# Stacked attention layers with normalisation over batches of small graphs

A Trainium2 kernel in raw Bass, and a series of changes to it. Each change is traced through the code, then its result is given.

Each `rows_pass` and `heads_pass` gives every engine its own program, and semaphore counts alone order them. A rows trip covers two groups of 512 rows and two layers, so it has four slots, with `a = s % 2` choosing the buffers and `s // 2` the layer. In `rows_pass` the PE fills PSUM banks, the scalar and vector engines evacuate them, Pool makes masks, powers and low parts, and the sync queue moves groups in and out. Weights pass through two `stage` buffers: the vector engine rounds the "hi" part into `whi`, Pool subtracts it into `wlo`, and `w_ready` counts finished weights. Four further semaphores, `v_ready`, `pow_done`, `ab_done` and `z0_done`, carry each slot's normalisation between the engines.

## The inputs

The reference program's inputs, by name, type and shape:

~~~text
x: float32 [128, 64, 384]
adj: float32 [128, 64, 64]
L0_gnn_Wl: float32 [2, 384, 384]
L0_gnn_bl: float32 [2, 384]
L0_gnn_Ws: float32 [2, 384, 384]
L0_gnn_bs: float32 [2, 384]
L0_gnn_Wr: float32 [2, 384, 384]
L0_gnn_br: float32 [2, 384]
L0_gnn_ln_w: float32 [2, 384]
L0_gnn_ln_b: float32 [2, 384]
L1_gnn_W_left: float32 [2, 384, 384]
L1_gnn_W_right: float32 [2, 384, 384]
L1_gnn_W_lin: float32 [2, 384, 384]
L1_gnn_b_lin: float32 [2, 384]
L1_gnn_ln_a: float32 [2, 384]
L1_gnn_ln_b: float32 [2, 384]
L2_gnn_Wq: float32 [384, 384]
L2_gnn_Wk: float32 [384, 384]
L2_gnn_Wv: float32 [384, 384]
L2_gnn_bv: float32 [384]
L2_gnn_Wo: float32 [384, 384]
L2_gnn_bo: float32 [384]
L3_gnn_Wq: float32 [384, 384]
L3_gnn_bq: float32 [384]
L3_gnn_Wk: float32 [384, 384]
L3_gnn_bk: float32 [384]
L3_gnn_Wv: float32 [384, 384]
L3_gnn_bv: float32 [384]
L3_gnn_beta: float32 []
~~~

## The kernel

This version passes the check below. Parts that the changes do not touch are left out, as marked.

~~~python
from contextlib import ExitStack
import concourse.bass as bass
from concourse import mybir
F32 = mybir.dt.float32
F32R = mybir.dt.float32r
ALU = mybir.AluOpType
ACT = mybir.ActivationFunctionType
AX = mybir.AxisListType
P = 128
S = 64
D = 384
KC = D // P
T = 4
R = T * P
GRAPHS = R // S
H = 12
HD = D // H
HP = P // HD
PAIRS = H // 2
DEN = D
DV = D + 1
RING = 3
SLOTS = 9
LATE_SLOTS = 7
SLOT = [0, 1, 2, 3, 4, 5, 6, 7, 8, 0, 1, 2, 3, 4, 5, 6, 0, 1, 2]
LOADED_BY = [9, 15, 19, 19]
class Steps:
    def __init__(self, eng, sem, per_body):
        self.eng, self.sem, self.per_body = eng, sem, per_body
    def begin(self, i):
        self.base, self.k = i * self.per_body, 0
    def mark(self, ins):
        self.k += 1
        ins.then_inc(self.sem, 1)
        return self.base + self.k
    def after(self, ins):
        self.eng.wait_ge(self.sem, self.mark(ins))
# ... lines 38 to 41 left out
def count(value):
    return max(value, 0) if isinstance(value, int) else value
def in_turns(eng, turns, body):
    body(0, turns == 1)
    if turns > 2:
        with eng.Fori(1, turns - 1) as i:
            body(i, False)
    if turns > 1:
        body(turns - 1, True)
def split_weights(sh, eng, part, first, end):
    for k in range(first, end):
        if part == "hi":
            eng.wait_ge(sh.w_in[k % 2], 16 * (k // 2 + 1))
            eng.tensor_copy(sh.whi[SLOT[k]][:, :, :], sh.stage[k % 2][:, :, :]).then_inc(sh.whi_done, 1)
        else:
            eng.wait_ge(sh.whi_done, k + 1)
            eng.tensor_tensor(sh.wlo[SLOT[k]][:, :, :], sh.stage[k % 2][:, :, :], sh.whi[SLOT[k]][:, :, :],
                              ALU.subtract).then_inc(sh.w_ready, 1)
def load_weights(sh, sync, first, end):
    for k in range(first, end):
        if k >= 2:
            sync.wait_ge(sh.w_ready, k - 1)
        sync.dma_start(sh.stage[k % 2][:, :, :], sh.w_dram[k]).then_inc(sh.w_in[k % 2], 16)
def rows_pass(nc, sh, groups, layer, first_weight, x_in, x_out, adj_d, adjt_d, vec_d):
# ... lines 66 to 68 left out
    GAIN, SHIFT = nvec - 2, nvec - 1
    NPROJ = 12 if soft else 4
    NROW = 8 if soft else 4
# ... lines 72 to 74 left out
    at_start = 3 if soft else 0
    def weights_of_slot(i, s):
        if not (isinstance(i, int) and i == 0):
            return 0, 0
        first = weight_from + at_start + 2 * s
        return min(first, weight_end), min(first + 2, weight_end)
    with ExitStack() as ctx:
        tag = f"l{layer}_"
        def sb(name, shape, dt=F32):
            return ctx.enter_context(nc.sbuf_tensor(tag + name, shape, dt))
        def sem(name):
            return ctx.enter_context(nc.semaphore(tag + name))
# ... lines 87 to 89 left out
        RW = R + S if soft else R
# ... lines 91 to 112 left out
        aggr = sb("aggr", [P, T, 2])
        fstats = sb("fstats", [P, T, 6])
        faggr = sb("faggr", [P, T, 2])
        ring = [ctx.enter_context(nc.psum_tensor(f"{tag}ring{k}", [P, 512], F32)) for k in range(RING)]
        scores = [ctx.enter_context(nc.psum_tensor(f"{tag}scores{k}", [P, 512], F32)) for k in range(2)]
        cbank = [ctx.enter_context(nc.psum_tensor(f"{tag}ctx{k}", [P, 512], F32)) for k in range(2)]
        DIAG = small[:, 11, :]
        NMX, ZS, DENS, REC, VAR, RSTD, AA, BB = (small[:, k, :] for k in range(8))
        FV, FR, FB = (small[:, k, :] for k in range(8, 11))
        vec_in = sem("vec_in")
        x_loaded = [sem(f"x_loaded{a}") for a in "ab"]
        adj_loaded = [sem(f"adj_loaded{a}") for a in "ab"]
        stored = [sem(f"stored{a}") for a in "ab"]
        cleared = sem("cleared")
        t_done = sem("t_done")
        ab_done = sem("ab_done")
        fb_done = sem("fb_done")
        f_done = sem("f_done")
        hi_done = sem("hi_done")
# ... lines 132 to 153 left out
        x_used = sem("x_used")
        y_done = sem("y_done")
        dve_steps = sem("dve_steps")
        final_steps = sem("final_steps")
        pool_steps = sem("pool_steps")
        block = ctx.enter_context(nc.Block())
        @block.sync
        def _(sync):
            def load(i, a, g):
                sync.dma_start(x[a][:, :, :], x_in[g]).then_inc(x_loaded[a], 16)
                for b in range(2):
                    half = slice(S * b, S * b + S)
                    sync.dma_start(adjt[a][half, :, :], adjt_d[g] if soft else adjt_d[b][g]).then_inc(adj_loaded[a], 16)
                    if not soft:
                        sync.dma_start(adjn[a][half, :, :], adj_d[b][g]).then_inc(adj_loaded[a], 16)
            load(0, 0, 0)
            load_weights(sh, sync, weight_from, min(weight_from + 2, weight_end))
            load(0, 1, 1)
            for l in range(2):
                for k in range(nvec):
                    sync.dma_start(vec[:, l, k, :], vec_d[l][k]).then_inc(vec_in, 16)
            load_weights(sh, sync, weight_from + 2, weight_end)
            def body(i, last):
                for a in range(2):
                    if not last:
                        sync.wait_ge(d_done, 4 * i + 3 + a)
                        sync.wait_ge(mask_done, 2 * i + a + 1)
                        sync.wait_ge(x_used, 2 * i + a + 1)
                        load(i + 1, a, 2 * i + 2 + a)
                    sync.wait_ge(y_done, 2 * i + a + 1)
                    sync.dma_start(x_out[2 * i + a], z[a][:, :, :]).then_inc(stored[a], 16)
            in_turns(sync, iters, body)
# ... lines 186 to 188 left out
        def _(pe):
            def transposes(n, a, src_x, i, freed=None, first=0):
# ... lines 191 to 195 left out
                for c in range(KC):
                    if freed is not None:
                        pe.wait_ge(freed, first + c + 1)
                    for t in range(T):
                        mm = nc.tensor.transpose(ring[c][:, t * P:(t + 1) * P], src[:, t, c * P:(c + 1) * P], sh.ident[:, :])
                    mm.then_inc(t_done, 1)
            def values(n, w0, count, bank, free):
# ... lines 203 to 214 left out
            def context(n):
                pe.wait_ge(d_done, n + 1)
                pe.wait_ge(v_evac, NROW * (n + 1))
                for t in range(T):
                    pe.wait_ge(c_evac, T * n + max(t - 1, 0))
                    for b in range(2 if soft else 1):
                        out = slice(S * b, S * b + S) if soft else slice(0, P)
# ... lines 222 to 225 left out
            def slot_soft(n, i, s, a, last):
                pe.wait_ge(f_done, KC * (n + 1))
                pe.wait_ge(e_done, n)
                for t in range(T):
                    for c in range(KC):
                        for b in range(2):
                            graph = slice((2 * t + b) * S, (2 * t + b + 1) * S)
                            mm = nc.tensor.matmul(scores[0][S * b:S * b + S, t * S:(t + 1) * S], hf[:, c, graph],
                                                  hf[:, c, graph], start=(c == 0), stop=(c == KC - 1))
                mm.then_inc(u_done, 1)
                pe.wait_ge(hi_done, KC * (n + 1))
                def free(k):
                    j = k - RING
                    if T <= j < 2 * T:
                        pe.wait_ge(vd_evac, T * n + j - T + 1)
                    elif j >= 0:
                        pe.wait_ge(v_evac, NROW * n + (j if j < T else j - T) + 1)
                w0 = first_weight + 3 * (s // 2)
                values(n, w0, range(NPROJ - 4), lambda k: ring[k % RING], free)
                pe.wait_ge(e_done, n + 1)
                pe.wait_ge(d_done, n)
                for t in range(T):
                    mm = nc.tensor.transpose(scores[1][:, t * P:(t + 1) * P], e[:, t, :, :].rearrange("p b j -> p (b j)"),
                                             sh.ident[:, :])
                mm.then_inc(et_done, 1)
                values(n, w0, range(NPROJ - 4, NPROJ), lambda k: ring[k % RING], free)
                if not (last and s == 3):
                    transposes(n + 1, 1 - a, s in (0, 3), i + (s == 3), v_evac, NROW * (n + 1) - RING)
                context(n)
            def slot_masked(n, i, s, a, last):
                w0 = first_weight + 3 * (s // 2)
                pe.wait_ge(hi_done, KC * (n + 1))
                for k in range(2 * KC):
                    w, m = SLOT[w0 + k // KC], k % KC
                    if k >= RING:
                        pe.wait_ge(ml_evac, 2 * KC * n + k - RING + 1)
                    terms = [(hh, ww, c) for hh, ww in ((hhi, sh.whi[w]), (hhi, sh.wlo[w]), (hlo, sh.whi[w]))
                             for c in range(KC)]
# ... lines 264 to 269 left out
                def free(k):
                    pe.wait_ge(c_evac, T * n)
                    if k >= 2:
                        pe.wait_ge(v_evac, NROW * n + k - 1)
                values(n, w0 + 2, range(0, 2), lambda k: cbank[k % 2], free)
                pe.wait_ge(ml_evac, 2 * KC * (n + 1))
                pe.wait_ge(d_done, n)
# ... lines 277 to 284 left out
                mm.then_inc(u_done, 1)
                values(n, w0 + 2, range(2, 4), lambda k: cbank[k % 2], free)
                if not (last and s == 3):
                    transposes(n + 1, 1 - a, s in (0, 3), i + (s == 3))
                context(n)
            pe.wait_ge(sh.const_in, sh.const_count)
            transposes(0, 0, True, 0)
            def body(i, last):
                for s in range(4):
                    n = 4 * i + s
                    if s in (0, 2):
                        pe.wait_ge(sh.w_ready, first_weight + 3 * (s // 2 + 1))
                    (slot_soft if soft else slot_masked)(n, i, s, s % 2, last)
            in_turns(pe, iters, body)
        @block.scalar
        def _(act):
            def chunks(n, from_x):
                for c in range(KC):
                    act.wait_ge(t_done, KC * n + c + 1)
                    act.wait_ge(u_done, n)
                    act.wait_ge(hi_done, count(KC * (n - 1) + c + 1))
                    act.wait_ge(lo_done, count(KC * (n - 1) + c + 1))
                    func = ACT.Copy if from_x else ACT.Relu
                    if soft:
                        nc.scalar.activation(hf[:, c, R:RW], ring[c][:, 0:S], func)
                    nc.scalar.activation(hf[:, c, 0:R], ring[c][:, :], func).then_inc(f_done, 1)
                    if soft:
                        act.wait_ge(v_done, NPROJ * n)
                        nc.scalar.activation(hhi[:, c, R:RW], ring[c][:, 0:S], func)
                        nc.scalar.activation(hhi[:, c, 0:R], ring[c][:, :], func).then_inc(hi_done, 1)
            def apply(n, a, i, s):
                act.wait_ge(ab_done, n + 1)
                if s < 2:
                    act.wait_ge(stored[a], 16 * i)
                for t in range(T):
                    ins = nc.scalar.activation(z[a][:, t, :], craw[:, t, 0:D], ACT.Identity, scale=AA[:, t:t + 1],
                                               bias=BB[:, t:t + 1])
                ins.then_inc(z0_done, 1)
            def final_apply(g, a):
                act.wait_ge(fb_done, g + 1)
                for t in range(T):
                    ins = nc.scalar.activation(z[a][:, t, :], z[a][:, t, :], ACT.Identity, scale=FR[:, t:t + 1],
                                               bias=FB[:, t:t + 1])
                ins.then_inc(y_done, 1)
            def context_out(n):
                for t in range(T):
                    act.wait_ge(c_done, T * n + t + 1)
                    act.wait_ge(z0_done, n)
                    nc.scalar.activation(craw[:, t, :], cbank[t % 2][:, 0:DV], ACT.Copy).then_inc(c_evac, 1)
            def body(i, last):
                for s in range(4):
                    n, a = 4 * i + s, s % 2
                    if soft:
                        act.wait_ge(mx_done, n + 1)
                        act.wait_ge(et_done, n)
                        act.wait_ge(v_ready, n)
                        for t in range(T):
                            nc.scalar.activation(e[:, t, 1, :], scores[0][:, t * S:(t + 1) * S], ACT.Exp,
                                                 bias=NMX[:, t:t + 1], scale=scale)
                            ins = nc.scalar.activation(e[:, t, 0, :], scores[0][:, t * S:(t + 1) * S], ACT.Exp,
                                                       bias=NMX[:, t:t + 1], scale=scale, accum_out=ZS[:, t:t + 1])
                        ins.then_inc(e_done, 1)
                        for t in range(T):
                            act.wait_ge(v_done, NPROJ * n + T + t + 1)
                            act.wait_ge(c_evac, T * n)
                            nc.scalar.activation(vdiag[:, t, 0:D], ring[(T + t) % RING][:, 0:D], ACT.Copy)\
                                .then_inc(vd_evac, 1)
                    else:
                        for k in range(2 * KC):
                            act.wait_ge(ml_done, 2 * KC * n + k + 1)
                            act.wait_ge(u_done, n)
                            nc.scalar.activation(mt[:, k // KC, k % KC, :], ring[k % RING][:, :], ACT.Copy)\
                                .then_inc(ml_evac, 1)
                        act.wait_ge(mx_done, n + 1)
                        nc.scalar.activation(e[:, :, :], ut[:, 0, :, :], ACT.Exp, scale=scale).then_inc(e_done, 1)
                    if not (last and s == 3):
                        chunks(n + 1, s in (0, 3))
                    if soft:
                        if s == 3:
                            final_apply(2 * i, 0)
                        elif s == 0 and not (isinstance(i, int) and i == 0):
                            final_apply(2 * i - 1, 1)
                        apply(n, a, i, s)
                    else:
                        context_out(n)
            chunks(0, True)
            in_turns(act, iters, body)
            if soft:
                final_apply(groups - 1, 1)
        @block.vector
        def _(dve):
            steps = Steps(dve, dve_steps, 4 * (8 if soft else 9))
            mx_step = Steps(dve, mx_steps, 1)
            fsteps = Steps(dve, final_steps, T + 1)
            def high_parts(n):
                for c in range(KC):
# ... lines 381 to 383 left out
                    nc.vector.tensor_copy(hhi[:, c, :], hf[:, c, :]).then_inc(hi_done, 1)
            def values_out(n, l, ks, bank):
                for k in ks:
                    dve.wait_ge(v_done, NPROJ * n + k + 1)
                    dve.wait_ge(c_done, T * n)
                    t, bias = k % T, vec[:, l, k // T, :]
                    if not soft:
                        parts = [(val[:, t, 0:D], slice(0, P))]
                    else:
                        first = 2 * t + (k >= 2 * T)
                        parts = [(val[S * b:S * b + S, (first + b) % GRAPHS, 0:D], slice(S * b, S * b + S)) for b in range(2)]
                    for out, half in parts:
                        ins = nc.vector.tensor_tensor(out, bank(k)[half, 0:D], bias[half, :], ALU.add)
                    ins.then_inc(v_evac, 1)
# ... lines 398 to 419 left out
            def normalise(n, last):
# ... lines 421 to 443 left out
                ins.then_inc(ab_done, 1)
            def apply(a, n, i, s):
                dve.wait_ge(ab_done, n + 1)
                if s < 2:
                    dve.wait_ge(stored[a], 16 * i)
                for t in range(T):
                    ins = nc.vector.tensor_scalar(z[a][:, t, :], craw[:, t, 0:D], AA[:, t:t + 1], BB[:, t:t + 1],
                                                  ALU.mult, ALU.add)
                ins.then_inc(z0_done, 1)
# ... lines 453 to 470 left out
            def final_apply(n, g, a):
                dve.wait_ge(fpow_done, g + 1)
                nc.vector.scalar_tensor_tensor(FB, faggr[:, :, 0], -1.0, FR, ALU.mult, ALU.mult).then_inc(fb_done, 1)
                fsteps.end()
                if soft:
                    return
                dve.wait_ge(fb_done, g + 1)
                for t in range(T):
                    ins = nc.vector.tensor_scalar(z[a][:, t, :], z[a][:, t, :], FR[:, t:t + 1], FB[:, t:t + 1],
                                                  ALU.mult, ALU.add)
                ins.then_inc(y_done, 1)
            FINAL = (final_sum, final_stats, final_apply)
            def final_step(k, i, s):
                if s == 3:
                    FINAL[k](4 * i + 2, 2 * i, 0)
                elif s == 0 and not (isinstance(i, int) and i == 0):
                    FINAL[k](4 * i - 1, 2 * i - 1, 1)
            if soft:
                nc.vector.memset(vdiag[:, :, DEN:DEN + 1], 1.0)
            else:
                nc.vector.memset(dt_[:, :, :], 0.0)
            nc.vector.memset(val[:, :, DEN:DEN + 1], 1.0).then_inc(cleared, 1)
            dve.wait_ge(cleared, 1)
            split_weights(sh, dve, "hi", weight_from, weight_from + at_start)
            if soft:
                maxima(0)
            else:
                high_parts(0)
            dve.wait_ge(vec_in, 16 * 2 * nvec)
            def body(i, last):
                steps.begin(i)
                for s in range(4):
                    n, l, a = 4 * i + s, s // 2, s % 2
                    if soft:
                        values_out(n, l, range(0, 3), lambda k: ring[k % RING])
                        split_weights(sh, dve, "hi", *weights_of_slot(i, s))
                        values_out(n, l, [3], lambda k: ring[k % RING])
                        final_step(0, i, s)
                        values_out(n, l, [8], lambda k: ring[k % RING])
                        final_step(1, i, s)
                        dve.wait_ge(et_done, n + 1)
                        dve.wait_ge(mask_done, 2 * i + a + 1)
                        dve.wait_ge(c_done, T * n)
                        steps.after(nc.vector.tensor_tensor(ediag[:, :, :], e[:, :, 0, :], dmask[a][:, :, :], ALU.mult))
                        steps.after(nc.vector.tensor_reduce(DIAG, ediag[:, :, :], AX.X, ALU.add))
                        values_out(n, l, [9], lambda k: ring[k % RING])
                        nc.vector.tensor_tensor(dt_[:, :, :].rearrange("p g i -> p (g i)"), scores[1][:, :],
                                                mask[a][:, :, :].rearrange("p g i -> p (g i)"), ALU.mult)\
                            .then_inc(d_done, 1)
                        values_out(n, l, [10, 11], lambda k: ring[k % RING])
                        final_step(2, i, s)
                    else:
                        split_weights(sh, dve, "hi", *weights_of_slot(i, s))
                        final_step(0, i, s)
                        final_step(1, i, s)
                        values_out(n, l, range(0, 2), lambda k: cbank[k % 2])
                        final_step(2, i, s)
                        dve.wait_ge(u_done, n + 1)
                        dve.wait_ge(mask_done, 2 * i + a + 1)
                        dve.wait_ge(e_done, n)
                        steps.after(nc.vector.tensor_tensor(ut[:, :, :, :].rearrange("p w t i -> p (w t i)"), scores[0][:, :],
                                                            mask[a][:, :, :, :].rearrange("p w t i -> p (w t i)"),
                                                            ALU.mult))
                        nc.vector.tensor_tensor(ut[:, 0, :, :], ut[:, 0, :, :], ut[:, 1, :, :], ALU.add).then_inc(mx_done, 1)
                        values_out(n, l, range(2, 4), lambda k: cbank[k % 2])
                        dve.wait_ge(e_done, n + 1)
                        dve.wait_ge(c_done, T * n)
                        for b in range(2):
                            half = slice(S * b, S * b + S)
                            ins = nc.vector.tensor_tensor(dt_[half, :, :].rearrange("p (t b) i -> p t b i", b=2)[:, :, b, :],
                                                          e[half, :, :], adjt[a][half, :, :], ALU.mult)
                        ins.then_inc(d_done, 1)
                        if not (last and s == 3):
                            high_parts(n + 1)
                    normalise(n, last and s == 3)
                    if not soft:
                        apply(a, n, i, s)
                steps.end()
            in_turns(dve, iters, body)
            for step in FINAL:
                step(4 * iters - 1, groups - 1, 1)
        @block.gpsimd
        def _(pool):
            steps = Steps(pool, pool_steps, 4 * T + (4 if soft else 0))
            def low_parts(n):
                for c in range(KC):
                    pool.wait_ge(hi_done, KC * n + c + 1)
                    pool.wait_ge(v_done, NPROJ * n)
                    nc.gpsimd.tensor_tensor(hlo[:, c, :], hf[:, c, :], hhi[:, c, :], ALU.subtract).then_inc(lo_done, 1)
            def tri(k):
                return sh.tri[:, k:k + 1, :].broadcast_to([P, T, S])
            def final_power(g):
                pool.wait_ge(fv_ready, g + 1)
                nc.gpsimd.tensor_tensor(FR, FV, sh.power[:, 0, :], ALU.pow).then_inc(fpow_done, 1)
            def masks(i, a):
                g = 2 * i + a
                pool.wait_ge(adj_loaded[a], (32 if soft else 64) * (i + 1))
                if soft:
                    pool.wait_ge(d_done, 4 * i)
                    def by_tile(ap):
                        return ap.rearrange("p (t b) i -> p t (b i)", b=2)
                    steps.after(nc.gpsimd.tensor_tensor(by_tile(mask[a][:, :, :]), by_tile(adjt[a][:, :, :]),
                                                        sh.sides[:, :, :].rearrange("p b i -> p (b i)").unsqueeze(1)
                                                        .broadcast_to([P, T, 2 * S]), ALU.mult))
                    for b in range(2):
                        half = slice(S * b, S * b + S)
                        ins = nc.gpsimd.tensor_tensor(dmask[a][half, :, :], by_tile(adjt[a][half, :, :])[:, :, S * b:S * b + S],
                                                      tri(1)[half], ALU.mult)
                        if b == 0:
                            steps.after(ins)
                else:
                    pool.wait_ge(mx_done, 4 * i)
                    nc.gpsimd.tensor_tensor(mask[a][:, 0, :, :], adjt[a][:, :, :], tri(3), ALU.mult)
                    ins = nc.gpsimd.tensor_tensor(mask[a][:, 1, :, :], adjn[a][:, :, :], tri(2), ALU.mult)
                ins.then_inc(mask_done, 1)
                pool.wait_ge(mask_done, g + 1)
            pool.wait_ge(sh.const_in, sh.const_count)
            split_weights(sh, pool, "lo", weight_from, weight_from + at_start)
            low_parts(0)
            pool.wait_ge(vec_in, 16 * 2 * nvec)
            def body(i, last):
                steps.begin(i)
                for s in range(4):
                    n, l, a = 4 * i + s, s // 2, s % 2
                    if l == 0:
                        masks(i, a)
                    if s == 3:
                        final_power(2 * i)
                    elif s == 0 and not (isinstance(i, int) and i == 0):
                        final_power(2 * i - 1)
                    if soft:
                        pool.wait_ge(vd_evac, T * (n + 1))
                        nc.gpsimd.tensor_tensor(vdiag[:, :, 0:D], vdiag[:, :, 0:D],
                                                vec[:, l:l + 1, 1, :].broadcast_to([P, T, D]), ALU.add).then_inc(vd_done, 1)
                    split_weights(sh, pool, "lo", *weights_of_slot(i, s))
                    if not (last and s == 3):
                        low_parts(n + 1)
                    pool.wait_ge(v_ready, n + 1)
                    nc.gpsimd.tensor_tensor(RSTD, VAR, sh.power[:, 0 if soft else 1, :], ALU.pow).then_inc(pow_done, 1)
                    pool.wait_ge(z0_done, n + 1)
                    for t in range(T):
                        steps.after(nc.gpsimd.tensor_tensor(z[a][:, t, :], z[a][:, t, :], vec[:, l, GAIN, :], ALU.mult))
                        nc.gpsimd.tensor_tensor(z[a][:, t, :], z[a][:, t, :], vec[:, l, SHIFT, :], ALU.add).then_inc(z_done, 1)
                steps.end()
            in_turns(pool, iters, body)
            final_power(groups - 1)
def heads_pass(nc, sh, groups, layer, first_weight, x_in, x_out, adj_d, rowvec_d, colvec_d, beta_d):
    iters = groups // 2
    project = layer == 2
    nrow = 2 if project else 1
    scale = float(D) ** -0.5 if project else float(HD) ** -0.5
    weight_from, weight_end = LOADED_BY[layer - 1], LOADED_BY[layer]
    WQ, WK, WV, WO = range(first_weight, first_weight + 4)
    UNITS = KC * T // 2
    HO = HD + 1
    with ExitStack() as ctx:
        tag = f"l{layer}_"
        def sb(name, shape, dt=F32):
            return ctx.enter_context(nc.sbuf_tensor(tag + name, shape, dt))
        def sem(name):
            return ctx.enter_context(nc.semaphore(tag + name))
        def bank(name):
            return ctx.enter_context(nc.psum_tensor(tag + name, [P, 512], F32))
# ... lines 634 to 665 left out
        FV, FR, FB = (small[:, k, :] for k in range(3))
# ... lines 667 to 714 left out
        def _(sync):
            def load(a, g):
                sync.dma_start(x[a][:, :, :], x_in[g]).then_inc(x_loaded[a], 16)
                for b in range(2):
                    sync.dma_start(adjp[a][S * b:S * b + S, :, :], adj_d[b][g]).then_inc(adj_loaded[a], 16)
            load(0, 0)
            for k in range(nrow):
                sync.dma_start(rowvec[:, k, :], rowvec_d[k]).then_inc(vec_in, 16)
            if not project:
                for k in range(2):
                    sync.dma_start(colvec[:, k, :], colvec_d[k], allow_slow_non_contiguous=True).then_inc(vec_in, 16)
                sync.dma_start(beta[:, :], beta_d).then_inc(vec_in, 16)
            load(1, 1)
            load_weights(sh, sync, weight_from, weight_end)
            def store(n, a):
                sync.wait_ge(y_done, n + 1)
                sync.dma_start(x_out[n], z[a][:, :, :]).then_inc(stored[a], 16)
            def body(n, i, a, first, last):
                if not first:
                    store(n - 1, 1 - a)
                if not (isinstance(i, int) and i == iters - 1):
                    sync.wait_ge(s_evac, UNITS * (n + 1))
                    sync.wait_ge(x_used, n + 1)
                    load(a, n + 2)
# ... lines 739 to 744 left out
        def _(pe):
# ... lines 746 to 760 left out
            def queries_keys(n, ks):
                for k in ks:
# ... lines 763 to 777 left out
                    mm.then_inc(qk_done, 1)
            def row_major(hi, lo, w, out):
                return products(out, [(hh(c), ww[:, c, :])
                                      for hh, ww in ((hi, sh.whi[w]), (hi, sh.wlo[w]), (lo, sh.whi[w]))
# ... lines 782 to 821 left out
            def outputs(n, t):
                pe.wait_ge(pt_evac, 2 * (T * n + t + 1))
                pe.wait_ge(n_done, T * n + max(t - 1, 0))
                for b in range(2):
                    rows = slice(S * b, S * b + S)
# ... lines 827 to 838 left out
            def results(n, ts, last):
                if isinstance(n, int) and n == 0:
                    pe.wait_ge(sh.w_ready, WO + 1)
                for t in ts:
                    if t >= 2:
# ... lines 844 to 848 left out
                    row_major(lambda c: ohi[:, t, c, :], lambda c: olo[:, t, c, :], SLOT[WO], ring[t % 2][:, 0:D])\
                        .then_inc(w_done, 1)
            pe.wait_ge(sh.w_ready, WV + 1)
            rows_transposed(0, 0, 0, range(KC))
            queries_keys(0, range(2 * KC))
            def body(n, i, a, first, last):
                pe.wait_ge(qk_evac, 2 * KC * (n + 1))
                pe.wait_ge(kd_evac, KC * (n + 1))
                if project and not first:
                    outputs_transposed(n - 1, range(0, 3))
                chunk_scores(n, 0)
                if project and not first:
                    outputs_transposed(n - 1, [3])
                values(n, range(0, 2))
                chunk_scores(n, 1)
                for t in range(2):
                    values(n, [t + 2])
                    sides(n, [t])
                if not last:
                    rows_transposed(n + 1, i + a, 1 - a, range(0, 2))
                chunk_scores(n, 2)
                sides(n, range(2, 4))
                if project and not first:
                    results(n - 1, range(0, 2), False)
                if not last:
                    rows_transposed(n + 1, i + a, 1 - a, [2])
                if project and not first:
                    results(n - 1, range(2, T), False)
                if not last:
                    queries_keys(n + 1, range(2 * KC - 1))
                probs_transposed(n, 0)
                if not last:
                    queries_keys(n + 1, [2 * KC - 1])
                for t in range(1, T):
                    probs_transposed(n, t)
                    outputs(n, t - 1)
                outputs(n, T - 1)
# ... lines 886 to 891 left out
        def _(act):
            def high_parts(n, cs):
                for c in cs:
                    act.wait_ge(t_done, KC * n + c + 1)
                    act.wait_ge(v_done, T * n)
                    nc.scalar.activation(hhi[:, c, :], row_banks[c][:, :], ACT.Copy).then_inc(hi_done, 1)
# ... lines 898 to 934 left out
            if not project:
                act.wait_ge(vec_in, vecs)
            high_parts(0, range(KC))
            queries_keys(0, range(2 * KC))
            def body(n, i, a, first, last):
                if project and not first:
                    outputs_high(n - 1)
                exponentials(n, range(0, 2))
                sides(n, range(0, 2))
                exponentials(n, range(2, 4))
                if not last:
                    high_parts(n + 1, range(0, 2))
                sides(n, range(2, 4))
                if not last:
                    high_parts(n + 1, [2])
                    queries_keys(n + 1, [0])
                exponentials(n, [4])
                if not last:
                    queries_keys(n + 1, [1])
                exponentials(n, [5])
                if not last:
                    queries_keys(n + 1, range(2, 2 * KC - 1))
                for t in range(T):
                    for half in range(2):
                        act.wait_ge(pt_done, 2 * (T * n + t) + half + 1)
                        act.wait_ge(o_done, T * n + max(t - 1, 0))
                        nc.scalar.activation(probt[t % 2][:, PAIRS // 2 * half:PAIRS // 2 * (half + 1), :]
                                             .rearrange("p m i -> p (m i)"), pt[half][:, 0:PAIRS // 2 * P], ACT.Copy)\
                            .then_inc(pt_evac, 1)
                    if t == 0 and not last:
                        queries_keys(n + 1, [2 * KC - 1])
# ... lines 966 to 969 left out
        def _(dve):
# ... lines 971 to 973 left out
            def low_parts(n, cs):
                for c in cs:
                    dve.wait_ge(hi_done, KC * n + c + 1)
                    dve.wait_ge(v_done, T * n)
                    nc.vector.tensor_tensor(hlo[:, c, :], row_banks[c][:, :], hhi[:, c, :], ALU.subtract).then_inc(lo_done, 1)
# ... lines 979 to 997 left out
            def keys_out(n, ks):
                for k in ks:
                    dve.wait_ge(qk_done, 2 * KC * n + k + 1)
                    dve.wait_ge(s_done, KC * n)
                    for part, out, src in key_parts(k, range(HP // 2, HP)):
                        if project:
                            ins = nc.vector.tensor_copy(out, src)
                        else:
                            ins = nc.vector.tensor_scalar(out, src, colvec[part, 1, k - KC:k - KC + 1], None, ALU.add)
                    ins.then_inc(kd_evac, 1)
            def values_out(n, ts):
                bias = rowvec[:, 0, :].rearrange("p (m q f) -> p m q f", q=2, f=HD)
                for t in ts:
                    dve.wait_ge(v_done, T * n + t + 1)
                    dve.wait_ge(side_done, count(T * n + t - 1))
                    dve.wait_ge(o_done, T * n)
                    src = ring[t % 2][:, 0:D].rearrange("p (m q f) -> p m q f", q=2, f=HD)
                    for b in range(2):
                        half = slice(S * b, S * b + S)
                        nc.vector.tensor_tensor(vside[half, t % 2, :, :], src[half, :, 1 - b, :], bias[half, :, 1 - b, :],
                                                ALU.add)
                        ins = nc.vector.tensor_tensor(val[half, 2 * t + b, :, b, 0:HD], src[half, :, b, :],
                                                      bias[half, :, b, :], ALU.add)
                    ins.then_inc(v_evac, 1)
# ... lines 1022 to 1053 left out
            def results_out(n, a, ts):
                dve.wait_ge(x_used, n + 1)
                for t in ts:
                    dve.wait_ge(w_done, T * n + t + 1)
                    nc.vector.tensor_tensor(z[a][:, t, :], ring[t % 2][:, 0:D], z[a][:, t, :], ALU.add).then_inc(w_evac, 1)
            def final_stats(n, a):
                fsteps.begin(n)
# ... lines 1061 to 1072 left out
            def final_apply(n, a):
                dve.wait_ge(fpow_done, n + 1)
                fsteps.after(nc.vector.scalar_tensor_tensor(FB, aggr[:, :, 0], -1.0, FR, ALU.mult, ALU.mult))
                for t in range(T):
                    ins = nc.vector.tensor_scalar(z[a][:, t, :], z[a][:, t, :], FR[:, t:t + 1], FB[:, t:t + 1],
                                                  ALU.mult, ALU.add)
                ins.then_inc(y_done, 1)
                fsteps.end()
            nc.vector.memset(keys[:, :, :, :, :], 0.0)
# ... lines 1082 to 1087 left out
            low_parts(0, range(KC))
            dve.wait_ge(vec_in, vecs)
            additive_mask(0, 0)
            keys_out(0, range(KC, 2 * KC))
            def body(n, i, a, first, last):
                steps.begin(n)
                if project and not first:
                    outputs_low(n - 1, range(0, 3))
                maxima(n, a, [0])
                if project and not first:
                    outputs_low(n - 1, [3])
                maxima(n, a, [1])
                values_out(n, range(0, 2))
                maxima(n, a, range(2, 4))
                values_out(n, range(2, 4))
                if not last:
                    low_parts(n + 1, range(0, 2))
                if not last and not project:
                    low_parts(n + 1, [2])
                maxima(n, a, [4])
                if project and not first:
                    results_out(n - 1, 1 - a, range(0, 2))
                if not last and project:
                    low_parts(n + 1, [2])
                if project and not first:
                    results_out(n - 1, 1 - a, range(2, T))
                maxima(n, a, [5])
                if not first:
                    final_stats(n - 1, 1 - a)
                if not last:
                    keys_out(n + 1, [KC])
                if first:
                    split_weights(sh, dve, "hi", weight_from, weight_end)
                else:
                    final_apply(n - 1, 1 - a)
                if not last:
                    keys_out(n + 1, [KC + 1])
                    additive_mask(i + a, 1 - a)
                    keys_out(n + 1, [KC + 2])
                divide(n, i, a)
                steps.end()
            slots(dve, body)
            if project:
                outputs_low(groups - 1, range(T))
                results_out(groups - 1, 1, range(T))
# ... lines 1133 to 1135 left out
        def _(pool):
            def take_off(n, units):
                for k in units:
                    c, u = k // 2, k % 2
                    ts = slice(2 * u, 2 * u + 2)
                    row = prob[:, c, ts, :, :].rearrange("p t h j -> p (t h) j")
                    pool.wait_ge(mx_done, UNITS * n + k + 1)
                    nc.gpsimd.tensor_tensor(row, row, mx[:, c, ts, :].rearrange("p t h -> p (t h)").unsqueeze(2)
                                            .broadcast_to([P, 2 * HP, S]), ALU.subtract)\
                        .then_inc(sub_done, 1)
            def final_power(n):
                pool.wait_ge(fv_ready, n + 1)
                nc.gpsimd.tensor_tensor(FR, FV, sh.power[:, 0, :], ALU.pow).then_inc(fpow_done, 1)
            pool.wait_ge(vec_in, vecs)
            def body(n, i, a, first, last):
                take_off(n, range(UNITS))
                if first:
                    split_weights(sh, pool, "lo", weight_from, weight_end)
                if project:
                    pool.wait_ge(x_loaded[a], 16 * (i + 1))
                    pool.wait_ge(stored[a], 16 * i)
                    nc.gpsimd.tensor_tensor(z[a][:, :, :], x[a][:, :, :], rowvec[:, 1:2, :].broadcast_to([P, T, D]), ALU.add)\
                        .then_inc(x_used, 1)
                if not first:
                    final_power(n - 1)
                if not project:
                    for t in range(T):
                        pool.wait_ge(n_done, T * n + t + 1)
                        ins = nc.gpsimd.tensor_tensor(z[a][:, t, :], z[a][:, t, :], x[a][:, t, :], ALU.add)
                    ins.then_inc(x_used, 1)
            slots(pool, body)
            final_power(groups - 1)
def shared(nc, ctx, early, weights, consts):
    sh = Shared()
    def sb(name, shape, dt=F32):
        return ctx.enter_context(nc.sbuf_tensor(name, shape, dt))
    def sem(name):
        return ctx.enter_context(nc.semaphore(name))
# ... lines 1174 to 1181 left out
    for k in range(LATE_SLOTS, SLOTS):
        sh.whi.append(early.enter_context(nc.sbuf_tensor(f"whi{k}", [P, KC, D], F32R)))
        sh.wlo.append(early.enter_context(nc.sbuf_tensor(f"wlo{k}", [P, KC, D], F32R)))
# ... lines 1185 to 1205 left out
def build(nc, a):
# ... lines 1207 to 1213 left out
    mid = [nc.dram_tensor(f"x{k}", a["x"].shape, F32, kind=a.get("mid_kind", "Internal")).ap() for k in range(1, 4)]
# ... lines 1215 to 1246 left out
def kernel(**inputs):
# ... lines 1248 to 1252 left out
    aps = {name: nc.dram_tensor(name, v.shape, mybir.dt.from_np(v.dtype), kind="ExternalInput").ap()
           for name, v in data.items()}
    aps["out"] = nc.dram_tensor("out", data["x"].shape, F32, kind="ExternalOutput").ap()
# ... lines 1256 to 1259 left out
~~~

## The check

Each version is built for the chip and then run in the instruction-level simulator with its race detector on. The run must end, and the outputs must be finite and agree with the reference within bounds. A version can fail by a data race (a PSUM bank conflict among them), a semaphore race, a deadlock, NaN or inf, wrong values, a read of memory that it has not written, or a refusal by the build. The simulator fills memory that was never written with NaN and refuses most reads of bytes that still belong to an earlier tile.

## Change 1, to the kernel above

~~~diff
--- before.py
+++ after.py
@@ -119,7 +119,7 @@
         DIAG = small[:, 11, :]
         NMX, ZS, DENS, REC, VAR, RSTD, AA, BB = (small[:, k, :] for k in range(8))
         FV, FR, FB = (small[:, k, :] for k in range(8, 11))
-        vec_in = sem("vec_in")
+        vec_in = [sem(f"vec_in{l}") for l in range(2)]
         x_loaded = [sem(f"x_loaded{a}") for a in "ab"]
         adj_loaded = [sem(f"adj_loaded{a}") for a in "ab"]
         stored = [sem(f"stored{a}") for a in "ab"]
@@ -166,13 +166,16 @@
                     sync.dma_start(adjt[a][half, :, :], adjt_d[g] if soft else adjt_d[b][g]).then_inc(adj_loaded[a], 16)
                     if not soft:
                         sync.dma_start(adjn[a][half, :, :], adj_d[b][g]).then_inc(adj_loaded[a], 16)
+            def load_vectors(l):
+                for k in range(nvec):
+                    sync.dma_start(vec[:, l, k, :], vec_d[l][k]).then_inc(vec_in[l], 16)
             load(0, 0, 0)
-            load_weights(sh, sync, weight_from, min(weight_from + 2, weight_end))
+            load_weights(sh, sync, weight_from, weight_from + 2)
+            load_vectors(0)
+            load_weights(sh, sync, weight_from + 2, weight_from + at_start)
             load(0, 1, 1)
-            for l in range(2):
-                for k in range(nvec):
-                    sync.dma_start(vec[:, l, k, :], vec_d[l][k]).then_inc(vec_in, 16)
-            load_weights(sh, sync, weight_from + 2, weight_end)
+            load_vectors(1)
+            load_weights(sh, sync, weight_from + max(at_start, 2), weight_end)
             def body(i, last):
                 for a in range(2):
                     if not last:
@@ -235,6 +238,8 @@
                 mm.then_inc(u_done, 1)
                 pe.wait_ge(hi_done, KC * (n + 1))
                 def free(k):
+                    if isinstance(n, int) and n == 0 and k % T == 0:
+                        pe.wait_ge(sh.w_ready, k // T + 1)
                     j = k - RING
                     if T <= j < 2 * T:
                         pe.wait_ge(vd_evac, T * n + j - T + 1)
@@ -292,7 +297,7 @@
             def body(i, last):
                 for s in range(4):
                     n = 4 * i + s
-                    if s in (0, 2):
+                    if s == 2 or (s == 0 and not soft):
                         pe.wait_ge(sh.w_ready, first_weight + 3 * (s // 2 + 1))
                     (slot_soft if soft else slot_masked)(n, i, s, s % 2, last)
             in_turns(pe, iters, body)
@@ -496,11 +501,13 @@
                 maxima(0)
             else:
                 high_parts(0)
-            dve.wait_ge(vec_in, 16 * 2 * nvec)
+            dve.wait_ge(vec_in[0], 16 * nvec)
             def body(i, last):
                 steps.begin(i)
                 for s in range(4):
                     n, l, a = 4 * i + s, s // 2, s % 2
+                    if s == 2:
+                        dve.wait_ge(vec_in[1], 16 * nvec)
                     if soft:
                         values_out(n, l, range(0, 3), lambda k: ring[k % RING])
                         split_weights(sh, dve, "hi", *weights_of_slot(i, s))
@@ -513,11 +520,10 @@
                         dve.wait_ge(c_done, T * n)
                         steps.after(nc.vector.tensor_tensor(ediag[:, :, :], e[:, :, 0, :], dmask[a][:, :, :], ALU.mult))
                         steps.after(nc.vector.tensor_reduce(DIAG, ediag[:, :, :], AX.X, ALU.add))
-                        values_out(n, l, [9], lambda k: ring[k % RING])
+                        values_out(n, l, [9, 10, 11], lambda k: ring[k % RING])
                         nc.vector.tensor_tensor(dt_[:, :, :].rearrange("p g i -> p (g i)"), scores[1][:, :],
                                                 mask[a][:, :, :].rearrange("p g i -> p (g i)"), ALU.mult)\
                             .then_inc(d_done, 1)
-                        values_out(n, l, [10, 11], lambda k: ring[k % RING])
                         final_step(2, i, s)
                     else:
                         split_weights(sh, dve, "hi", *weights_of_slot(i, s))
@@ -587,11 +593,13 @@
             pool.wait_ge(sh.const_in, sh.const_count)
             split_weights(sh, pool, "lo", weight_from, weight_from + at_start)
             low_parts(0)
-            pool.wait_ge(vec_in, 16 * 2 * nvec)
+            pool.wait_ge(vec_in[0], 16 * nvec)
             def body(i, last):
                 steps.begin(i)
                 for s in range(4):
                     n, l, a = 4 * i + s, s // 2, s % 2
+                    if s == 2:
+                        pool.wait_ge(vec_in[1], 16 * nvec)
                     if l == 0:
                         masks(i, a)
                     if s == 3:
@@ -621,6 +629,10 @@
     scale = float(D) ** -0.5 if project else float(HD) ** -0.5
     weight_from, weight_end = LOADED_BY[layer - 1], LOADED_BY[layer]
     WQ, WK, WV, WO = range(first_weight, first_weight + 4)
+    def weights_of_slot(n):
+        if not isinstance(n, int) or n > 1:
+            return 0, 0
+        return min(weight_from + 2 * n, weight_end), min(weight_from + 2 * n + 2, weight_end)
     UNITS = KC * T // 2
     HO = HD + 1
     with ExitStack() as ctx:
@@ -1116,10 +1128,9 @@
                     final_stats(n - 1, 1 - a)
                 if not last:
                     keys_out(n + 1, [KC])
-                if first:
-                    split_weights(sh, dve, "hi", weight_from, weight_end)
-                else:
+                if not first:
                     final_apply(n - 1, 1 - a)
+                split_weights(sh, dve, "hi", *weights_of_slot(n))
                 if not last:
                     keys_out(n + 1, [KC + 1])
                     additive_mask(i + a, 1 - a)
@@ -1149,8 +1160,6 @@
             pool.wait_ge(vec_in, vecs)
             def body(n, i, a, first, last):
                 take_off(n, range(UNITS))
-                if first:
-                    split_weights(sh, pool, "lo", weight_from, weight_end)
                 if project:
                     pool.wait_ge(x_loaded[a], 16 * (i + 1))
                     pool.wait_ge(stored[a], 16 * i)
@@ -1158,6 +1167,7 @@
                         .then_inc(x_used, 1)
                 if not first:
                     final_power(n - 1)
+                split_weights(sh, pool, "lo", *weights_of_slot(n))
                 if not project:
                     for t in range(T):
                         pool.wait_ge(n_done, T * n + t + 1)
~~~

The change splits `vec_in` per layer, reorders the weight and vector loads, lets `free` wait on `sh.w_ready` per projection, issues the `dt_` product after `values_out` of 10 and 11, and spreads `heads_pass` splits over two slots. Two things are to be checked: whether every `w_ready` count that `load_weights` awaits is reachable, and whether each projection in `values` starts after its weight's `w_ready`.

Weight k is loaded once `sh.w_ready` is at least `k - 1`, and its "lo" split lifts the count to k + 1. In the soft pass the splits before `body` cover weights 0 to 2 and reach 3; slots 0, 1 and 2 then split two each. Those pairs await 2 and 3, 4 and 5, 6 and 7, all given by preceding splits. In the masked pass weights 9 to 14 await 8 to 13: 9 are ready on entry, and the pairs of slots 0 and 1 make 11 and 13. In `heads_pass` with `layer == 2`, weights 15 to 18 await 14 to 17: 15 are ready on entry, and slot 0's pair makes 17.

`slot_soft` hands `free` to `values` for k from 0 to 11. At `n == 0` tiles 0, 4 and 8 wait for 1, 2 and 3, the counts of weights 0, 1 and 2. Their splits precede `maxima(0)` and `low_parts(0)`, so they need no projection. At `s == 2` the wait for 6 covers weights 3 to 5.

The moved `dt_` product holds no tile back: `free(10)` awaits `vd_evac` 4n + 4, `free(11)` awaits `v_evac` 8n + 5, and within the slot the PE awaits `d_done` n + 1 only in `context`.

Verdict: it passes the check.

Result: the version passed the check.

## Change 2, on top of change 1

~~~diff
--- before.py
+++ after.py
@@ -598,8 +598,6 @@
                 steps.begin(i)
                 for s in range(4):
                     n, l, a = 4 * i + s, s // 2, s % 2
-                    if s == 2:
-                        pool.wait_ge(vec_in[1], 16 * nvec)
                     if l == 0:
                         masks(i, a)
                     if s == 3:
~~~

The change removes the Pool engine's wait on `vec_in[1]` at `s == 2` in `rows_pass`, while the vector engine keeps its own. Two things are to be checked: whether `vd_evac` for that slot already implies that the second layer's `vec` rows have landed before `vdiag` is added to, and whether `z0_done` implies the same for the `GAIN` and `SHIFT` reads in the masked variant.

At `s == 2` Pool's first read of `vec[:, 1, ...]` in the soft variant is the `vdiag` addition, behind `pool.wait_ge(vd_evac, T * (n + 1))`. The scalar engine raises that count from tiles 4 to 7, each after its `v_done`. On the PE, `free(3)` has j = 0 and awaits `v_evac` 8n + 1, and `free(6)` awaits 8n + 4. Those increments come from `values_out(n, l, range(0, 3), ...)` and `values_out(n, l, [3], ...)` in the same slot, which the vector engine issues only after `dve.wait_ge(vec_in[1], 16 * nvec)`. A full `vd_evac` therefore stands behind all `nvec` loads, and the later `GAIN` and `SHIFT` reads follow it on Pool.

In the masked variant Pool reads `vec` only after `pool.wait_ge(z0_done, n + 1)`. There the vector engine's `apply` raises `z0_done` once per slot, so count n + 1 belongs to this slot's `apply`. It is issued after the same `vec_in[1]` wait at the head of that slot. Pool's masks, powers and low parts touch no `vec` row, so nothing reads one earlier.

Verdict: it passes the check.

Result: the version passed the check.

## Change 3, on top of change 1

~~~diff
--- before.py
+++ after.py
@@ -365,11 +365,11 @@
                     if not (last and s == 3):
                         chunks(n + 1, s in (0, 3))
                     if soft:
+                        apply(n, a, i, s)
                         if s == 3:
                             final_apply(2 * i, 0)
                         elif s == 0 and not (isinstance(i, int) and i == 0):
                             final_apply(2 * i - 1, 1)
-                        apply(n, a, i, s)
                     else:
                         context_out(n)
             chunks(0, True)
@@ -514,7 +514,6 @@
                         values_out(n, l, [3], lambda k: ring[k % RING])
                         final_step(0, i, s)
                         values_out(n, l, [8], lambda k: ring[k % RING])
-                        final_step(1, i, s)
                         dve.wait_ge(et_done, n + 1)
                         dve.wait_ge(mask_done, 2 * i + a + 1)
                         dve.wait_ge(c_done, T * n)
@@ -524,7 +523,7 @@
                         nc.vector.tensor_tensor(dt_[:, :, :].rearrange("p g i -> p (g i)"), scores[1][:, :],
                                                 mask[a][:, :, :].rearrange("p g i -> p (g i)"), ALU.mult)\
                             .then_inc(d_done, 1)
-                        final_step(2, i, s)
+                        final_step(1, i, s)
                     else:
                         split_weights(sh, dve, "hi", *weights_of_slot(i, s))
                         final_step(0, i, s)
@@ -549,6 +548,8 @@
                         if not (last and s == 3):
                             high_parts(n + 1)
                     normalise(n, last and s == 3)
+                    if soft:
+                        final_step(2, i, s)
                     if not soft:
                         apply(a, n, i, s)
                 steps.end()
@@ -566,8 +567,14 @@
             def tri(k):
                 return sh.tri[:, k:k + 1, :].broadcast_to([P, T, S])
             def final_power(g):
+                pool.wait_ge(y_done, g)
                 pool.wait_ge(fv_ready, g + 1)
                 nc.gpsimd.tensor_tensor(FR, FV, sh.power[:, 0, :], ALU.pow).then_inc(fpow_done, 1)
+            def final_powers(i, s):
+                if s == 3:
+                    final_power(2 * i)
+                elif s == 0 and not (isinstance(i, int) and i == 0):
+                    final_power(2 * i - 1)
             def masks(i, a):
                 g = 2 * i + a
                 pool.wait_ge(adj_loaded[a], (32 if soft else 64) * (i + 1))
@@ -602,10 +609,8 @@
                         pool.wait_ge(vec_in[1], 16 * nvec)
                     if l == 0:
                         masks(i, a)
-                    if s == 3:
-                        final_power(2 * i)
-                    elif s == 0 and not (isinstance(i, int) and i == 0):
-                        final_power(2 * i - 1)
+                    if not soft:
+                        final_powers(i, s)
                     if soft:
                         pool.wait_ge(vd_evac, T * (n + 1))
                         nc.gpsimd.tensor_tensor(vdiag[:, :, 0:D], vdiag[:, :, 0:D],
@@ -613,6 +618,8 @@
                     split_weights(sh, pool, "lo", *weights_of_slot(i, s))
                     if not (last and s == 3):
                         low_parts(n + 1)
+                    if soft:
+                        final_powers(i, s)
                     pool.wait_ge(v_ready, n + 1)
                     nc.gpsimd.tensor_tensor(RSTD, VAR, sh.power[:, 0 if soft else 1, :], ALU.pow).then_inc(pow_done, 1)
                     pool.wait_ge(z0_done, n + 1)
~~~

The change moves the soft variant's final normalisation steps later on the scalar, vector and Pool engines, and makes `final_power` wait for `y_done`. Two things are to be checked: whether the waits on `fv_ready`, `pow_done`, `fb_done` and `y_done` form no cycle in the new order, and whether `FR` and `FB` are overwritten only after the previous `final_apply` has read them.

In a soft slot with a final step the vector engine issues `final_step(1, i, s)`, then `normalise`, then `final_step(2, i, s)`. Pool runs `final_powers(i, s)` on the statistics issued ahead of `normalise`, and only then waits on `v_ready` and raises `pow_done`. So both `pow_done` and `fpow_done` rest on work issued before their waiters. The scalar engine takes `ab_done`, then `fb_done`, the order in which they are raised. `y_done` at g is owed by earlier slots: at s = 3 group 2i - 1 was applied in slot 4i, at s = 0 group 2i - 2 in slot 4i - 1. No wait closes a circle.

Pool writes `FR` in `final_power(g)`; the vector engine writes `FB` after `fpow_done` reaches g + 1. Their last readers in the soft variant are the four activations of `final_apply(g - 1)`, and the last one raises `y_done` to g. The Trainium skill's PSUM page states that the scalar queue is strict FIFO, so the other three are finished too. `pool.wait_ge(y_done, g)` precedes the `FR` write, and `fpow_done` carries that order to `FB`.

Verdict: it passes the check.

Result: the version passed the check.

## Change 4, on top of change 3

~~~diff
--- before.py
+++ after.py
@@ -19,7 +19,7 @@
 PAIRS = H // 2
 DEN = D
 DV = D + 1
-RING = 3
+RING = 4
 SLOTS = 9
 LATE_SLOTS = 7
 SLOT = [0, 1, 2, 3, 4, 5, 6, 7, 8, 0, 1, 2, 3, 4, 5, 6, 0, 1, 2]
@@ -297,7 +297,7 @@
             def body(i, last):
                 for s in range(4):
                     n = 4 * i + s
-                    if s == 2 or (s == 0 and not soft):
+                    if s in (0, 2):
                         pe.wait_ge(sh.w_ready, first_weight + 3 * (s // 2 + 1))
                     (slot_soft if soft else slot_masked)(n, i, s, s % 2, last)
             in_turns(pe, iters, body)
@@ -365,11 +365,11 @@
                     if not (last and s == 3):
                         chunks(n + 1, s in (0, 3))
                     if soft:
-                        apply(n, a, i, s)
                         if s == 3:
                             final_apply(2 * i, 0)
                         elif s == 0 and not (isinstance(i, int) and i == 0):
                             final_apply(2 * i - 1, 1)
+                        apply(n, a, i, s)
                     else:
                         context_out(n)
             chunks(0, True)
~~~

The change raises `RING` to four, restores the `w_ready` wait at `s == 0` for both variants, and puts `final_apply` before `apply` again on the scalar engine. Two things are to be checked: whether each write to `ring[k % RING]`, `ring[3]` across slots included, follows that bank's evacuation, and whether `fb_done` reaches `final_apply` without needing the `apply` queued behind it.

Four `ring`, two `scores` and two `cbank` banks make 8, exactly what the Trainium skill's PSUM page gives. In the soft pass tiles 4 to 7 await `v_evac` 8n + 1 to 8n + 4, and tiles 8 to 11 await `vd_evac` 4n + 1 to 4n + 4: each is the evacuation of tile k - 4, in the same bank. `transposes` into `ring[0]` to `ring[2]` await `v_evac` 8n + 5 to 8n + 7, tiles 8 to 10. `ring[3]` holds tile 11, and `context(n)` awaits 8n + 8 before the next slot's tile 3. Masked slots clear all six tiles with `pe.wait_ge(ml_evac, 2 * KC * (n + 1))`.

`fb_done` comes from `final_step(2, i, s)`, behind `normalise`, whose last increment is `ab_done`. Pool raises `fpow_done` and `pow_done` before `pool.wait_ge(z0_done, n + 1)`, its wait on `apply(n)`. The `y_done` count in `final_power` concerns earlier groups, so `fb_done` arrives with `apply` still queued.

The restored wait at `s == 0` asks for 3, which the splits ahead of `maxima(0)` and `low_parts(0)` give.

Verdict: it passes the check.

Result: the version passed the check.

## Change 5, on top of change 1

~~~diff
--- before.py
+++ after.py
@@ -629,10 +629,6 @@
     scale = float(D) ** -0.5 if project else float(HD) ** -0.5
     weight_from, weight_end = LOADED_BY[layer - 1], LOADED_BY[layer]
     WQ, WK, WV, WO = range(first_weight, first_weight + 4)
-    def weights_of_slot(n):
-        if not isinstance(n, int) or n > 1:
-            return 0, 0
-        return min(weight_from + 2 * n, weight_end), min(weight_from + 2 * n + 2, weight_end)
     UNITS = KC * T // 2
     HO = HD + 1
     with ExitStack() as ctx:
@@ -1128,9 +1124,10 @@
                     final_stats(n - 1, 1 - a)
                 if not last:
                     keys_out(n + 1, [KC])
-                if not first:
+                if first:
+                    split_weights(sh, dve, "hi", weight_from, weight_end)
+                else:
                     final_apply(n - 1, 1 - a)
-                split_weights(sh, dve, "hi", *weights_of_slot(n))
                 if not last:
                     keys_out(n + 1, [KC + 1])
                     additive_mask(i + a, 1 - a)
@@ -1160,6 +1157,8 @@
             pool.wait_ge(vec_in, vecs)
             def body(n, i, a, first, last):
                 take_off(n, range(UNITS))
+                if first:
+                    split_weights(sh, pool, "lo", weight_from, weight_end)
                 if project:
                     pool.wait_ge(x_loaded[a], 16 * (i + 1))
                     pool.wait_ge(stored[a], 16 * i)
@@ -1167,7 +1166,6 @@
                         .then_inc(x_used, 1)
                 if not first:
                     final_power(n - 1)
-                split_weights(sh, pool, "lo", *weights_of_slot(n))
                 if not project:
                     for t in range(T):
                         pool.wait_ge(n_done, T * n + t + 1)
~~~

The change removes the `heads_pass` version of `weights_of_slot` and splits all of that pass's weights in the first slot on the vector and Pool engines. Two things are to be checked: whether `load_weights`, the "hi" split and the "lo" split can alternate over the two `stage` buffers to the end within that slot, and whether no `whi` or `wlo` slot is overwritten while matmuls still read it.

For `layer == 2` the range is weights 15 to 18, with `sh.w_ready` at 15 on entry. Loads 15 and 16 await 14 and 15 and fill `stage[1]` and `stage[0]`. The vector engine's "hi" splits raise `whi_done` to 16 and 17, Pool's "lo" splits raise `w_ready` to 16 and 17, and those are the counts that loads 17 and 18 await. Pool reaches its splits after `take_off(n, range(UNITS))`, which needs six `mx_done`; all six maxima precede the "hi" splits on the vector engine. Both engines cover all four weights in slot 0, so each "lo" wait, up to `whi_done` 19, has its "hi" split there.

`SLOT` sends weights 15 to 18 to slots 6, 0, 1 and 2. The two rows passes take six weights each, so `WQ`, `WK` and `WV` are 12 to 14, in slots 3 to 5; `WO` is 15, read after `w_ready` 16. Before `body`, `keys_out(0, ...)` awaits `qk_done` from this pass's matmuls. By the Trainium skill's TensorE page matmuls complete in program order, so earlier passes' reads of 6, 0, 1 and 2 are over.

Verdict: it passes the check.

Result: the version passed the check.
